# A change to a kernel

A Trainium2 kernel in raw Bass. Each change is traced through the code before it is run; then its result is given, and at the end why.

## The inputs

From the reference program:

~~~python
kernel_name = 'mk_seq_postln_d2_jaxref_r8_02b5e2'
~~~

The reference program's inputs, by name, type and shape:

~~~text
L0_attn_x: float32 [4, 256, 256]
L0_attn_wq: float32 [256, 256]
L0_attn_wk: float32 [256, 256]
L0_attn_wv: float32 [256, 256]
L0_attn_wo: float32 [256, 256]
L0_attn_fq1_w: float32 [16, 16]
L0_attn_fq1_b: float32 [16]
L0_attn_fq2_w: float32 [16, 16]
L0_attn_fq2_b: float32 [16]
L0_attn_fk1_w: float32 [16, 16]
L0_attn_fk1_b: float32 [16]
L0_attn_fk2_w: float32 [16, 16]
L0_attn_fk2_b: float32 [16]
L0_attn_norm_w: float32 [16]
L0_ffn_W_gate: float32 [16, 256]
L0_ffn_W_qkv: float32 [768, 256]
L1_attn_qkv_w: float32 [6144, 256]
L1_attn_out_w: float32 [256, 2048]
L1_attn_gate_w: float32 [2048, 256]
L1_attn_norm_w: float32 [2048]
L1_ffn_norm1_w: float32 [256]
L1_ffn_norm2_w: float32 [256]
L1_ffn_wq: float32 [256, 2048]
L1_ffn_wk: float32 [256, 512]
L1_ffn_wv: float32 [256, 512]
L1_ffn_wo: float32 [2048, 256]
L1_ffn_gate_w: float32 [256, 8]
L1_ffn_w1: float32 [8, 256, 512]
L1_ffn_w3: float32 [8, 256, 512]
L1_ffn_w2: float32 [8, 512, 256]
~~~

## The kernel

This version passes the check below. Parts that the changes do not touch are left out, as marked.

~~~python
from contextlib import ExitStack
import numpy as np
import concourse.bass as bass
from concourse import mybir
F32 = mybir.dt.float32
F32R = mybir.dt.float32r
BF16 = mybir.dt.bfloat16
ALU = mybir.AluOpType
ACT = mybir.ActivationFunctionType
X = mybir.AxisListType.X
P = 128
LEAD = 8
EPS = 1e-5
BATCH, SEQ, D = 4, 256, 256
TOK = BATCH * SEQ
NT = TOK // P
KD = D // P
TPB = SEQ // P
CAUSAL = 384
H0, HD0 = 16, 16
H1, HD1 = 32, 64
PAIRS = H1 // 2
HQ, HKV, HDQ = 16, 4, 128
GROUP = HQ // HKV
EXPERTS, FF = 8, 512
# ... lines 26 to 31 left out
class Core:
    def __init__(self, nc, dram, out, ctx):
        self.nc, self.dram, self.out, self.ctx = nc, dram, out, ctx
        self.ps = ctx.enter_context(nc.psum_tensor("ps", [P, 8, 512], F32))
# ... lines 36 to 39 left out
        self.ident = self.consts[:, C_IDENT:C_IDENT + P]
        self.tri = self.consts[:, C_TRI:C_TRI + CAUSAL]
        self.parity = self.consts[:, C_PAR:C_PAR + 2]
        self.iota = self.consts[:, C_IOTA:C_IOTA + 16]
        self.ident16 = self.tile(ctx, "ident16", [P, P], BF16)
        self.neg16 = self.tile(ctx, "neg16", [P, CAUSAL], BF16)
# ... lines 46 to 48 left out
        self.scratch = self.tile(ctx, "scratch", [P, NT, D])
# ... lines 50 to 55 left out
    def tile(self, ctx, name, shape, dt=F32):
        return ctx.enter_context(self.nc.sbuf_tensor(name, shape, dt))
    def sems(self, ctx, prefix, names):
        return [self.ctx.enter_context(self.nc.semaphore(f"{prefix}_{n}")) for n in names.split()]
    def cleared_sems(self, names):
        return [self.spent.pop(0) for _ in names.split()]
def give_lead(eng, sems):
    for s in sems:
        eng.sem_inc(s, LEAD)
def need(eng, sem, value):
    if value > 0:
        eng.wait_ge(sem, value)
class Chain:
    def __init__(self, eng, sem, base=0):
        self.eng, self.sem, self.base, self.n = eng, sem, base, 0
    def __call__(self, ins):
        self.n += 1
        ins.then_inc(self.sem, 1)
        self.eng.wait_ge(self.sem, self.base + self.n)
# ... lines 75 to 82 left out
def keep_warm(c, pe, out, n):
    for _ in range(n):
        pe.matmul(out, c.warm16[:, 0:P], c.warm16[:, 0:out.shape[1]], start=True, stop=True)
def layer0_linear_attention(c):
    nc, ps = c.nc, c.ps
    QUADS = 4
    KEPT = 5
    ROWS = 32
    with ExitStack() as ctx:
        def sb(name, shape, dt=F32):
            return c.tile(ctx, "a_" + name, shape, dt)
# ... lines 94 to 99 left out
        q_all = sb("q_all", [P, KD, TOK])
# ... lines 101 to 106 left out
        o_sb = sb("o_sb", [P, 2, 512])
# ... lines 108 to 113 left out
        pe_sems = p_ps, map_ps, s_ps, pv_ps, o_turned, on_turned, wo_ps = c.sems(ctx, "a", "p_ps map_ps s_ps pv_ps o_turned on_turned wo_ps")
        dve_sems = x_split, w_hi, w_split, made16, f_ready, sm_ready, sum_ready, var_ready, r_ready, on_ready, y_ready, bias_ready = c.sems(
            ctx, "a", "x_split w_hi w_split made16 f_ready sm_ready sum_ready var_ready r_ready on_ready y_ready bias_ready")
        act_sems = x_hi, p_ready, second_ready, o_ready, sq_ready, sd_ready, oT_ready = c.sems(
# ... lines 118 to 133 left out
        def _(sp):
# ... lines 135 to 146 left out
        def _(pool):
# ... lines 148 to 153 left out
        def _(dve):
# ... lines 155 to 169 left out
            def masks(b, quad):
                n = QUADS * b + quad
                dve.wait_ge(s_ps, n + 1)
                need(dve, pv_ps, n - KEPT + 1)
                for two in range(2):
                    dve.tensor_tensor(s_m[:, n % KEPT, 2 * two:2 * two + 2, :], ps[:, 2 + 2 * two:4 + 2 * two, 0:CAUSAL],
                                      c.tri.unsqueeze(1).broadcast_to((P, 2, CAUSAL)), ALU.mult).then_inc(sm_ready, 1)
# ... lines 177 to 190 left out
            def add(b):
# ... lines 192 to 225 left out
        def _(act):
# ... lines 227 to 230 left out
            def projected(n):
                kind, half, m = order[n]
                act.wait_ge(p_ps, n + 1)
                if kind == V:
                    dst = v_all[:, 4 * half + 2 * m:4 * half + 2 * m + 2, :].rearrange("p t d -> p (t d)")
                else:
                    dst = (q_all, k_all)[kind][:, m, half * 512:(half + 1) * 512]
# ... lines 238 to 287 left out
        def _(pe):
            def project(n):
# ... lines 290 to 299 left out
                else:
                    cols, tok = slice(m * P, (m + 1) * P), slice(half * 512, (half + 1) * 512)
# ... lines 302 to 312 left out
            def scores(b, quad):
                par, m = quad // 2, quad % 2
                n = QUADS * b + quad
                tok, late = slice(b * SEQ, (b + 1) * SEQ), slice(b * SEQ + P, (b + 1) * SEQ)
                if n == 0:
                    pe.wait_ge(f_ready, seconds(len(mapped)))
                need(pe, sm_ready, 2 * n)
                groups = [(ps[:, 2 + g, :], slice(ROWS * g, ROWS * (g + 1))) for g in range(4)]
                for bank, rows in groups:
                    pe.matmul(bank[:, 0:SEQ], k_map[rows, m, b * SEQ:b * SEQ + P], q_par[rows, par, m, tok], start=True, stop=True)
                for bank, rows in groups:
                    mm = pe.matmul(bank[:, SEQ:CAUSAL], k_map[rows, m, late], q_par[rows, par, m, late], start=True, stop=True)
                mm.then_inc(s_ps, 1)
            def values(b, quad):
                par, m = quad // 2, quad % 2
                n = QUADS * b + quad
                pe.wait_ge(p_ready, 9 + b)
                if quad == 0:
                    need(pe, on_ready, TPB * b)
                if quad == 2:
                    need(pe, oT_ready, b)
                pe.wait_ge(sm_ready, 2 * n + 2)
                out = ps[:, 6 + quad // 2, quad % 2 * SEQ:(quad % 2 + 1) * SEQ]
                heads = [(out[ROWS * g:ROWS * g + HD0, :], slice((8 * m + 2 * g + par) * HD0, (8 * m + 2 * g + par + 1) * HD0)) for g in range(4)]
                for g, (o, h) in enumerate(heads):
                    pe.matmul(o, v_all[:, TPB * b, h], s_m[:, n % KEPT, g, 0:SEQ], start=True, stop=False)
                for g, (o, h) in enumerate(heads):
                    mm = pe.matmul(o[:, P:SEQ], v_all[:, TPB * b + 1, h], s_m[:, n % KEPT, g, SEQ:CAUSAL], start=False, stop=True)
                mm.then_inc(pv_ps, 1)
            def turn(b):
                pe.wait_ge(o_ready, 2 * b + 2)
                for t in range(TPB):
                    for j in range(QUADS):
                        mm = pe.transpose(ps[:, 6 + t, j * P:(j + 1) * P], o_sb[:, j // 2, j % 2 * SEQ + t * P:j % 2 * SEQ + (t + 1) * P], c.ident)
                    mm.then_inc(o_turned, 1)
            def turn_back(b):
                pe.wait_ge(on_ready, TPB * (b + 1))
# ... lines 350 to 373 left out
            pe.wait_ge(p_ready, 12)
# ... lines 375 to 399 left out
def normalise(c, tag, src, dst, rms=False, turned=None, weight=None, store=False, following=None, rms_too=None):
    nc, ps = c.nc, c.ps
    with ExitStack() as ctx:
        def sb(name, shape, dt=F32):
            return c.tile(ctx, f"{tag}_{name}", shape, dt)
# ... lines 405 to 414 left out
        if not c.norm_sems:
            c.norm_sems = c.sems(ctx, "norm", names)
# ... lines 417 to 420 left out
        def _(pool):
# ... lines 422 to 424 left out
        def _(sp):
# ... lines 426 to 429 left out
            if store:
                for t in range(NT):
                    sp.wait_ge(n_ready, so["n_ready"] + t + 1)
                    sp.dma_start(c.out[:, t, :], dst[:, t, :]).then_inc(stored, 16)
                sp.wait_ge(stored, so["stored"] + 16 * NT)
        @block.vector
        def _(dve):
            if rms:
                dve.wait_ge(stat_done, so["stat_done"] + NT)
                dve.tensor_scalar(var[:], sd[:], 1.0 / D, EPS, ALU.mult, ALU.add).then_inc(var_ready, 1)
            else:
# ... lines 441 to 446 left out
                dve.tensor_scalar(var[:], mv[:, :, 1], EPS, None, ALU.add).then_inc(var_ready, 1)
            dve.wait_ge(sd_ready, so["sd_ready"] + 1)
            dve.reciprocal(rstd[:], sd[:]).then_inc(rstd_ready, 1)
            dve.wait_ge(rstd_ready, so["rstd_ready"] + 1)
            if rms_too is not None:
# ... lines 452 to 456 left out
                dve.tensor_scalar(rstd2[:], var[:], EPS, None, ALU.add).then_inc(var_ready, 1)
                dve.wait_ge(sd_ready, so["sd_ready"] + 2)
                dve.reciprocal(rstd2[:], sd[:]).then_inc(rstd_ready, 1)
# ... lines 460 to 464 left out
            for t in range(NT if rms_too is None else 0):
                if rms:
                    dve.tensor_scalar(dst[:, t, :], src[:, t, :], rstd[:, t:t + 1], None, ALU.mult).then_inc(n_ready, 1)
                else:
                    dve.tensor_scalar(dst[:, t, :], src[:, t, :], mv[:, t, 0:1], rstd[:, t:t + 1], ALU.subtract, ALU.mult).then_inc(n_ready, 1)
            if turned in ("split", "both"):
                for n in range(4):
                    half, k = n // 2, n % 2
                    dve.wait_ge(hi_ready, so["hi_ready"] + n + 1)
                    cols = slice(half * 512, (half + 1) * 512)
                    if weight is None:
                        dve.tensor_tensor(c.xTl[:, k, cols], ps[:, n, :], c.xTh[:, k, cols].bitcast(F32), ALU.subtract).then_inc(lo_ready, 1)
                    else:
                        dve.scalar_tensor_tensor(c.xTl[:, k, cols], ps[:, n, :], wcol[:, k:k + 1], c.xTh[:, k, cols].bitcast(F32),
                                                 ALU.mult, ALU.subtract).then_inc(lo_ready, 1)
        @block.scalar
        def _(act):
# ... lines 482 to 488 left out
            if rms_too is not None:
                act.wait_ge(var_ready, so["var_ready"] + 2)
                act.activation(sd[:], rstd2[:], ACT.Sqrt).then_inc(sd_ready, 1)
                for t in range(NT):
                    act.activation(dst[:, t, :], src[:, t, :], ACT.Identity, scale=rstd[:, t:t + 1], bias=shift[:, t:t + 1])
            if weight is not None:
                act.wait_ge(w_in, so["w_in"] + 16)
            for n in range(4 if turned else 0):
                half, k = n // 2, n % 2
                act.wait_ge(turn_ps, so["turn_ps"] + n + 1)
                if turned == "both":
                    act.activation(c.xT[:, k, half * 512:(half + 1) * 512], ps[:, n, :], ACT.Copy)
                to = (c.xT if turned == "whole" else c.xTh)[:, k, half * 512:(half + 1) * 512]
                if weight is None:
                    act.activation(to, ps[:, n, :], ACT.Copy).then_inc(hi_ready, 1)
                else:
                    act.activation(to, ps[:, n, :], ACT.Copy, scale=wcol[:, k:k + 1]).then_inc(hi_ready, 1)
        @block.tensor
        def _(pe):
            if turned:
                keep_warm(c, pe, ps[:, 7, :], 20)
            for n in range(4 if turned else 0):
                half, k = n // 2, n % 2
                pe.wait_ge(n_ready, so["n_ready"] + 4 * half + 4)
                for t in range(4):
                    mm = pe.transpose(ps[:, n, t * P:(t + 1) * P], (dst if rms_too is None else rms_too)[:, 4 * half + t, k * P:(k + 1) * P], c.ident)
                mm.then_inc(turn_ps, 1)
            if turned:
                keep_warm(c, pe, ps[:, 7, :], 10)
        raised = {"stat_done": NT, "mean_done": 0 if rms else NT, "var_ready": 2 if rms_too is not None else 1,
                  "sd_ready": 2 if rms_too is not None else 1, "rstd_ready": 5 if rms_too is not None else 1,
                  "n_ready": NT,
                  "w_in": 16 if weight is not None else 0, "turn_ps": 4 if turned else 0, "hi_ready": 4 if turned else 0,
                  "lo_ready": 4 if turned in ("split", "both") else 0, "stored": 16 * NT if store else 0}
        c.norm_counts = {n: so[n] + raised[n] for n in raised}
# ... lines 524 to 533 stand in the diff
        wh, wl = c.wh_gated, c.wl_gated
# ... lines 535 to 562 stand in the diff
                sp.sem_clear(sem)
# ... lines 564 to 589 stand in the diff
            dve.tensor_tensor(top, emax, erec, ALU.mult)
            link(dve.tensor_tensor(eq, e, wide(emax), ALU.is_equal))
            link(dve.scalar_tensor_tensor(cand, eq, -16.0, c.iota.unsqueeze(1).broadcast_to((P, NT, H0)), ALU.mult, ALU.add))
# ... lines 593 to 761 stand in the diff
        def sb(name, shape, dt=F32):
            return c.tile(ctx, "d_" + name, shape, dt)
        self.c = c
        self.stage = sb("stage", [P, self.PROJ + D + 1])
        self.wh = sb("wh", [P, KD, 3 * P], F32R)
        self.wl = sb("wl", [P, KD, 3 * P], F32R)
        self.stage_v = sb("stage_v", [P, KD, 2, P])
        self.wvh = sb("wvh", [P, KD, 2, P], F32R)
        self.wvl = sb("wvl", [P, KD, 2, P], F32R)
        self.wo = sb("wo", [P, D])
        self.wo_hi = sb("wo_hi", [P, D], F32R)
        self.wo_lo = sb("wo_lo", [P, D], F32R)
        self.nought = sb("nought", [P, 1])
        self.qk_in, self.g_in, self.v_in, self.o_in, self.zeroed = c.sems(ctx, "d", "qk_in g_in v_in o_in zeroed")
        self.qk_high, self.qk_split, self.g_high, self.g_split, self.v_high, self.v_split, self.o_scaled, self.o_high, self.o_split = c.sems(
            ctx, "d", "qk_high qk_split g_high g_split v_high v_split o_scaled o_high o_split")
    def projections(self, tile, cols):
        return tile.rearrange("p (k n) -> p k n", k=KD)[:, :, cols]
    def load_qk(self, sp, n):
        cols = slice(0, 2 * P)
        source = self.projections(self.c.dram["w_decay"][n % PAIRS][:, 0:self.PROJ], cols)
        sp.dma_start(self.projections(self.stage[:, 0:self.PROJ], cols), source).then_inc(self.qk_in, 16)
    def load_g(self, sp, n):
        cols = slice(2 * P, 3 * P)
        source = self.projections(self.c.dram["w_decay"][n % PAIRS][:, 0:self.PROJ], cols)
        sp.dma_start(self.projections(self.stage[:, 0:self.PROJ], cols), source).then_inc(self.g_in, 16)
    def load_v(self, sp, n):
        for j in range(2):
            source = self.projections(self.c.dram["w_decay"][(2 * n + j) % PAIRS][:, 0:self.PROJ], slice(3 * P, 4 * P))
            sp.dma_start(self.stage_v[:, :, j, :], source).then_inc(self.v_in, 16)
    def load_o(self, sp, n):
        sp.dma_start(self.stage[:, self.PROJ:], self.c.dram["w_decay"][n % PAIRS][:, self.PROJ:]).then_inc(self.o_in, 16)
    def split_qk(self, pool, n):
# ... lines 795 to 797 left out
        pool.tensor_tensor(wh, qk, self.nought[:].unsqueeze(1).broadcast_to((P, KD, 2 * P)), ALU.add).then_inc(self.qk_high, 1)
        pool.wait_ge(self.qk_high, n + 1)
        pool.tensor_tensor(wl, qk, wh.bitcast(F32), ALU.subtract).then_inc(self.qk_split, 1)
    def split_g(self, pool, n):
# ... lines 802 to 804 left out
        pool.tensor_tensor(wh, g, self.nought[:].unsqueeze(1).broadcast_to((P, KD, P)), ALU.add).then_inc(self.g_high, 1)
        pool.wait_ge(self.g_high, n + 1)
        pool.tensor_tensor(wl, g, wh.bitcast(F32), ALU.subtract).then_inc(self.g_split, 1)
    def split_v(self, pool, n):
        stage, wh, wl = (t[:].rearrange("p k j n -> p (k j n)") for t in (self.stage_v, self.wvh, self.wvl))
        pool.wait_ge(self.v_in, 32 * (n + 1))
        pool.tensor_tensor(wh, stage, self.nought[:].broadcast_to((P, KD * 2 * P)), ALU.add).then_inc(self.v_high, 1)
        pool.wait_ge(self.v_high, n + 1)
        pool.tensor_tensor(wl, stage, wh.bitcast(F32), ALU.subtract).then_inc(self.v_split, 1)
    def split_o(self, pool, n):
        wo, norm_w = self.stage[:, self.PROJ:self.PROJ + D], self.stage[:, self.PROJ + D:].broadcast_to((P, D))
        pool.wait_ge(self.o_in, 16 * (n + 1))
        pool.tensor_tensor(self.wo[:], wo, norm_w, ALU.mult).then_inc(self.o_scaled, 1)
        pool.wait_ge(self.o_scaled, n + 1)
        pool.tensor_tensor(self.wo_hi[:], self.wo[:], self.nought[:].broadcast_to((P, D)), ALU.add).then_inc(self.o_high, 1)
        pool.wait_ge(self.o_high, n + 1)
        pool.tensor_tensor(self.wo_lo[:], self.wo[:], self.wo_hi[:].bitcast(F32), ALU.subtract).then_inc(self.o_split, 1)
    def high_o(self, act, n):
        act.wait_ge(self.o_in, 16 * (n + 1))
        act.activation(self.wo_hi[:], self.stage[:, self.PROJ:self.PROJ + D], ACT.Copy, scale=self.stage[:, self.PROJ + D:]).then_inc(self.o_high, 1)
# ... lines 825 to 840 left out
def layer1_decay_attention(c, pre, following):
    nc, ps = c.nc, c.ps
    HALF = TOK // 2
    STEPS = 2 * PAIRS
    with ExitStack() as ctx:
        def sb(name, shape, dt=F32):
            return c.tile(ctx, "d_" + name, shape, dt)
# ... lines 848 to 850 left out
        decay = sb("decay", [P, 2, CAUSAL])
        q_T = sb("q_T", [P, HALF])
# ... lines 853 to 855 left out
        s_m = sb("s_m", [P, 2, 4, CAUSAL])
        sq = sb("sq", [P, HALF])
        sq_sum = sb("sq_sum", [P, TOK])
# ... lines 859 to 864 left out
        (decay_in,) = c.sems(ctx, "d", "decay_in")
        qk_ps, v_ps, g_ps, s_ps, pv_ps, op_ps, ss_ps = c.sems(ctx, "d", "qk_ps v_ps g_ps s_ps pv_ps op_ps ss_ps")
        sm_ready, og_ready, out_lo, qk_lo, var_ready, rs_ready = c.sems(ctx, "d", "sm_ready og_ready out_lo qk_lo var_ready rs_ready")
        qk_out, v_out, g_out, out_hi, qk_hi, sq_ready, acc_out, sd_ready = c.sems(ctx, "d", "qk_out v_out g_out out_hi qk_hi sq_ready acc_out sd_ready")
        sq_added, zeros = c.sems(ctx, "d", "sq_added zeros")
# ... lines 870 to 872 left out
        def _(sp):
# ... lines 874 to 878 left out
            for s in range(STEPS):
                if s + 2 < STEPS:
# ... lines 881 to 895 left out
        def _(pool):
# ... lines 897 to 901 left out
            for s in range(STEPS + 1):
# ... lines 903 to 911 left out
                if s >= 1:
                    cols = slice((s - 1) // PAIRS * HALF, ((s - 1) // PAIRS + 1) * HALF)
                    pool.wait_ge(sq_ready, s)
                    pool.tensor_tensor(sq_sum[:, cols], sq_sum[:, cols], sq[:], ALU.add).then_inc(sq_added, 1)
        @block.vector
        def _(dve):
            def low_queries(s):
                dve.wait_ge(qk_hi, 2 * s + 1)
                dve.tensor_tensor(q_lo, q_T[:], q_hi.bitcast(F32), ALU.subtract).then_inc(qk_lo, 1)
# ... lines 921 to 923 left out
            def mask(s, b):
                dve.wait_ge(s_ps, 2 * s + b + 1)
# ... lines 926 to 928 left out
                dve.tensor_tensor(s_m[:, s % 2, 2 * b:2 * b + 2, :], ps[:, 2 + 2 * b:4 + 2 * b, 0:CAUSAL], decay[:], ALU.mult).then_inc(sm_ready, 1)
            def gate_out(s):
                dve.wait_ge(pv_ps, s + 1)
                dve.wait_ge(g_out, s + 1)
                need(dve, out_hi, s)
                dve.scalar_tensor_tensor(gated[:], gate[:, s % 2, :], 1.0, ps[:, VALUES_OF, :], ALU.add, ALU.mult).then_inc(og_ready, 1)
# ... lines 935 to 938 left out
            def variance(half):
                cols = slice(4 * half, 4 * half + 4)
                dve.wait_ge(ss_ps, half + 1)
                dve.tensor_scalar(stat[:, 0, cols], ps[:, 3, 0:4], 1.0 / (H1 * HD1), EPS, ALU.mult, ALU.add).then_inc(var_ready, 1)
            def scale(half):
                cols = slice(4 * half, 4 * half + 4)
# ... lines 945 to 979 left out
        def _(act):
# ... lines 981 to 990 left out
            def root(half):
                cols = slice(4 * half, 4 * half + 4)
# ... lines 993 to 1032 left out
        def _(pe):
# ... lines 1034 to 1047 left out
            def values_in(j):
# ... lines 1049 to 1053 left out
                for t in (2 * b, 2 * b + 1):
                    cols = slice(first + t * P, first + (t + 1) * P)
# ... lines 1056 to 1062 left out
            def scores(s):
                pe.wait_ge(qk_lo, 2 * s + 2)
                pe.wait_ge(v_out, s + 1)
                for b in range(2):
                    heads = [(ps[:, 2 + 2 * b + h, :], slice(h * HD1, (h + 1) * HD1)) for h in range(2)]
                    queries, late = slice(b * SEQ, (b + 1) * SEQ), slice(b * SEQ + P, (b + 1) * SEQ)
                    for n, (k, q) in enumerate(((k_hi, q_lo), (k_lo, q_hi), (k_hi, q_hi))):
                        for bank, rows in heads:
                            pe.matmul(bank[:, 0:SEQ], k[rows, b, :], q[rows, queries], start=(n == 0), stop=(n == 2))
                    for bank, rows in heads:
                        mm = pe.matmul(bank[:, SEQ:CAUSAL], k_T[rows, late], q_T[rows, late], start=True, stop=True)
                    mm.then_inc(s_ps, 1)
            def values(s):
                need(pe, sq_ready, s)
                pe.wait_ge(v_out, 2 * (s // 2) + 2)
                for b in range(2):
                    pe.wait_ge(sm_ready, 2 * s + b + 1)
                    outs = [ps[r:r + HD1, VALUES_OF, b * SEQ:(b + 1) * SEQ] for r in (0, HD1)]
                    for n, out in enumerate(outs):
                        pe.matmul(out, v[:, s // 2 % 2, TPB * b, s % 2, n * HD1:(n + 1) * HD1], s_m[:, s % 2, 2 * b + n, 0:SEQ], start=True, stop=False)
                    for n, out in enumerate(outs):
                        mm = pe.matmul(out[:, P:SEQ], v[:, s // 2 % 2, TPB * b + 1, s % 2, n * HD1:(n + 1) * HD1], s_m[:, s % 2, 2 * b + n, SEQ:CAUSAL], start=False, stop=True)
                mm.then_inc(pv_ps, 1)
# ... lines 1086 to 1124 left out
        def sb(name, shape, dt=F32):
            return c.tile(ctx, "e_" + name, shape, dt)
# ... lines 1127 to 1149 left out
def layer1_grouped_attention(c, pre, spent):
    nc, ps = c.nc, c.ps
    PIECES = 1 + GROUP
    with ExitStack() as ctx:
        def sb(name, shape, dt=F32):
            return c.tile(ctx, "e_" + name, shape, dt)
# ... lines 1156 to 1162 left out
        q_T = sb("q_T", [P, 2, TOK])
        by_cos = sb("by_cos", [P, 2, 512])
        by_sin = sb("by_sin", [P, 2, 512])
        neg_max = sb("neg_max", [P, 4, 2])
        sums = sb("sums", [P, 4, 2])
        rsum = sb("rsum", [P, 4, 2])
        probs = sb("probs", [P, 4, CAUSAL])
        probsT = sb("probsT", [P, 2, CAUSAL])
        o_hi = sb("o_hi", [P, 2, SEQ], F32R)
        o_lo = sb("o_lo", [P, 2, SEQ], F32R)
        table = sb("table", [P, 1])
        stage_in, wo_in = c.sems(ctx, "e", "stage_in wo_in")
        pe_sems = proj_ps, v_ps, s_ps, t_ps, pv_ps, wo_ps = c.sems(ctx, "e", "proj_ps v_ps s_ps t_ps pv_ps wo_ps")
        dve_sems = w_hi, w_split, turned_ps, nm_ready, rs_ready, v_copied, pT_ready, wo_high, wo_split, o_low = c.sems(
            ctx, "e", "w_hi w_split turned_ps nm_ready rs_ready v_copied pT_ready wo_high wo_split o_low")
        act_sems = v_ready, p_ready, o_high = c.sems(ctx, "e", "v_ready p_ready o_high")
        pool_sems = roped, pn_ready = c.sems(ctx, "e", "roped pn_ready")
        block = ctx.enter_context(nc.Block())
        ITEMS = GROUP * BATCH
# ... lines 1182 to 1187 left out
        at = {key: n for n, key in enumerate(ring)}
# ... lines 1189 to 1206 left out
        def _(sp):
# ... lines 1208 to 1215 left out
        def _(pool):
            give_lead(pool, pool_sems)
            def rotate(key, count, slot):
                pool.wait_ge(turned_ps, count)
                dst = k_T[:, half_of(key)] if key[0] == "k" else q_T[:, key[1] // 2 % 2, half_of(key)]
# ... lines 1221 to 1236 left out
        def _(dve):
# ... lines 1238 to 1400 left out
TILE = 256
TILES = (2 * TOK + EXPERTS * (TILE - 1)) // TILE
SLOTS = TILES * TILE
# ... lines 1404 to 1406 left out
        def sb(name, shape, dt=F32):
            return c.tile(ctx, "f_" + name, shape, dt)
        self.c = c
        self.rows = c.nc.dram_tensor("slot_rows", (SLOTS, D), F32).ap()
# ... lines 1411 to 1430 left out
def layer1_experts(c, pre):
    nc, ps = c.nc, c.ps
    W1, W3, W2, WC = pre.W1, pre.W3, pre.W2, pre.WC
    FT = FF // P
    PARTS = (slice(W1, W3), slice(W3, W2), slice(W2, WC))
    GATHERS = 4
    with ExitStack() as ctx:
        def sb(name, shape, dt=F32):
            return c.tile(ctx, "f_" + name, shape, dt)
# ... lines 1440 to 1445 left out
        earlier = sb("earlier", [P, EXPERTS + 1, EXPERTS])
# ... lines 1447 to 1450 left out
        picked = sb("picked", [P, 2, NT, EXPERTS])
# ... lines 1452 to 1456 left out
        table = sb("table", [P, 1])
# ... lines 1458 to 1460 left out
        rows = sb("rows", [P, TILES, 2, D])
# ... lines 1462 to 1476 left out
        z_ps, lg_ps, rank_ps, t_ps, a_ps, b_ps, y_ps = c.cleared_sems("z_ps lg_ps rank_ps t_ps a_ps b_ps y_ps")
        chain, hot_ready, slots_ready, expert_ready, d_ready, p_ready, w_split, x_low, h_ready, lo_ready, y_out, var_ready, rstd_ready, n_ready = c.cleared_sems(
            "chain hot_ready slots_ready expert_ready d_ready p_ready w_split x_low h_ready lo_ready y_out var_ready rstd_ready n_ready")
        z_copied, ex_ready, w_high, x_high, silu_ready, hi_ready, sd_ready = c.cleared_sems("z_copied ex_ready w_high x_high silu_ready hi_ready sd_ready")
# ... lines 1481 to 1705 left out
            def turn(j):
                rows_landed(pe, j)
                need(pe, x_low, KD * (j - 1))
                for k in range(KD):
                    for h in range(2):
                        at = k * TILE + h * P
                        mm = pe.transpose(ps[:, 6 + j % 2, at:at + P], rows[:, j, h, k * P:(k + 1) * P], c.ident)
                mm.then_inc(t_ps, 1)
# ... lines 1714 to 1762 left out
    ident = np.eye(P)
# ... lines 1764 to 1768 left out
    par = np.stack([(np.arange(P) // HD0 % 2 == n) * float(HD0) ** -0.5 for n in range(2)], axis=1)
    iota = np.tile(np.arange(16.0), (P, 1))
# ... lines 1771 to 1838 left out
~~~

## The check

Each version is built for the chip and then run in the instruction-level simulator with its race detector on. The run must end, and the outputs must be finite and agree with the reference within bounds. A version can fail by a data race, a semaphore race, a deadlock, NaN or inf, wrong values, a read of memory that it has not written, or a refusal by the build. The simulator fills memory that was never written with NaN and refuses most reads of bytes that still belong to an earlier tile. The race detector takes semaphore waits and drains, with what follows from them, as order. Queue order serves between TensorE's matmuls and transposes, except in the row-tile case below; on another engine it does not order a compute instruction's write after an earlier compute instruction's read, whatever the distance. It also counts as data races, when nothing orders them, two engines on one PSUM bank and 32-partition quadrant, reads included; two matmuls from different row tiles of one tiling mode into one bank and quadrant; and two Pool instructions in which different Q7 cores both read or both write the same 16 partitions, the cores being counted from each operand's start partition. A wait on an engine's compute instruction covers its earlier compute instructions. Most reads of SBUF or PSUM bytes last written under another tensor's name are refused, padding included.

## Change 1, to the kernel above

~~~diff
--- before.py
+++ after.py
@@ -524,10 +524,12 @@
 def layer0_gated_attention(c, following):
     nc, ps = c.nc, c.ps
     QKV = 3 * D
-    SLOTS = 2
-    ITEMS = SLOTS * H0
-    QUADS = ITEMS // 4
-    PAD = 32
+    ROWS = PAD = 32
+    SPREAD = P + HD0
+    PER = H0 // 2
+    STEPS = BATCH * PER
+    QUADS = STEPS // 2
+    KEPT, KEPT_T = 3, 4
     with ExitStack() as ctx:
         def sb(name, shape, dt=F32):
             return c.tile(ctx, "g_" + name, shape, dt)
@@ -535,28 +537,32 @@
         z_T = sb("z_T", [H0, TOK])
         gate = sb("gate", [P, 6, NT, H0])
         gstat = sb("gstat", [P, 6, NT])
-        picked = sb("picked", [P, 2, H0, HD0])
-        k_tok = sb("k_tok", [P, NT, HD0])
-        v_pad = sb("v_pad", [P, NT, PAD])
-        k_pad = c.scratch[:].rearrange("p t (a n) -> p t a n", a=2)
-        k_rows = sb("k_rows", [P, 8, TOK])
+        picked = sb("picked", [P, 2, 2, H0, HD0])
+        kv_tok = sb("kv_tok", [P, NT, 2, PAD])
+        k_pad = sb("k_pad", [P, NT, 2 * SPREAD])
+        k_par = sb("k_par", [P, 2, TOK])
         q_all = c.xT
-        q_T = sb("q_T", [P, SLOTS, KD, SEQ])
-        v_seq = sb("v_seq", [P, SLOTS, TPB, PAD])
-        neg_max = sb("neg_max", [P, 4, 2])
-        probs = sb("probs", [P, 4, CAUSAL])
-        probsT = sb("probsT", [P, 8, CAUSAL])
+        neg_max = sb("neg_max", [P, 4, 2, 2])
+        probs = sb("probs", [P, KEPT, 2, CAUSAL])
+        probsT = sb("probsT", [P, KEPT_T, 2, CAUSAL])
         o_sb = sb("o_sb", [P, 2, 512])
         o_tok = sb("o_tok", [P, 2, H0, HD0])
         rsum = sb("rsum", [P, 2, H0])
-        table = sb("table", [P, 1])
-        pool_sems = (padded,) = c.sems(ctx, "g", "padded")
-        pe_sems = z_ps, lg_ps, kv_ps, q_ps, kT_ps, s_ps, t_ps, pv_ps, o_turned = c.sems(
+        (padded,) = c.sems(ctx, "g", "padded")
+        z_ps, lg_ps, kv_ps, q_ps, kT_ps, s_ps, t_ps, pv_ps, o_turned = c.sems(
             ctx, "g", "z_ps lg_ps kv_ps q_ps kT_ps s_ps t_ps pv_ps o_turned")
-        dve_sems = z_ready, picked_ps, k_ready, copied, nm_ready, pT_ready, rs_ready, o_scaled, kT_copied, chain = c.sems(
-            ctx, "g", "z_ready picked_ps k_ready copied nm_ready pT_ready rs_ready o_scaled kT_copied chain")
-        act_sems = z_copied, e_ready, q_ready, kT_ready, p_ready, o_ready = c.sems(ctx, "g", "z_copied e_ready q_ready kT_ready p_ready o_ready")
+        z_ready, picked_ps, kv_ready, nm_ready, pT_ready, rs_ready, o_scaled, chain = c.sems(
+            ctx, "g", "z_ready picked_ps kv_ready nm_ready pT_ready rs_ready o_scaled chain")
+        z_copied, e_ready, q_ready, k_ready, kT_ready, p_ready, o_ready = c.sems(
+            ctx, "g", "z_copied e_ready q_ready k_ready kT_ready p_ready o_ready")
         block = ctx.enter_context(nc.Block())
+        def banks(n):
+            return 2 * (n % 2)
+        def heads(n):
+            quad, par = n % PER // 2, n % 2
+            return [(4 * quad + par, par, 2 * (quad % 2), quad // 2), (4 * quad + par + 2, par, 2 * (quad % 2) + 1, quad // 2)]
+        def out_bank(b, t):
+            return ps[:, 0 if b == BATCH - 1 and t == 1 else 7, :]
         @block.sync
         def _(sp):
             for sem in c.spent:
@@ -564,26 +570,23 @@
             following.load(sp)
         @block.gpsimd
         def _(pool):
-            give_lead(pool, pool_sems)
-            pool.memset(c.scratch[:], 0.0).then_inc(padded, 1)
-            pool.memset(v_pad[:], 0.0).then_inc(padded, 1)
-            pool.wait_ge(padded, LEAD + 2)
-            pool.memset(v_pad[:, :, HD0:HD0 + 1], 1.0).then_inc(padded, 1)
-            pool.memset(k_rows[:], 0.0).then_inc(padded, 1)
+            pool.memset(kv_tok[:], 0.0).then_inc(padded, 1)
+            pool.memset(k_pad[:], 0.0).then_inc(padded, 1)
+            pool.wait_ge(padded, 1)
+            pool.memset(kv_tok[:, :, 1, HD0:HD0 + 1], 1.0).then_inc(padded, 1)
             following.prepare(pool)
         @block.vector
         def _(dve):
-            give_lead(dve, dve_sems)
-            link = Chain(dve, chain, LEAD)
+            link = Chain(dve, chain)
             z, e, cand, one_hot, top_hot, eq = (gate[:, n] for n in range(6))
             nmax, esum, emax, erec, top, first = (gstat[:, n] for n in range(6))
             def wide(a):
                 return a.unsqueeze(2).broadcast_to((P, NT, H0))
-            dve.wait_ge(lg_ps, LEAD + 1)
+            dve.wait_ge(lg_ps, 1)
             logits = ps[:, 0, 0:NT * H0].rearrange("p (t h) -> p t h", t=NT)
             link(dve.tensor_reduce(nmax, logits, X, ALU.max, negate=True))
             dve.tensor_tensor(z, logits, wide(nmax), ALU.add).then_inc(z_ready, 1)
-            dve.wait_ge(e_ready, LEAD + 1)
+            dve.wait_ge(e_ready, 1)
             dve.tensor_reduce(esum, e, X, ALU.add)
             link(dve.tensor_reduce(emax, e, X, ALU.max))
             link(dve.reciprocal(erec, esum))
@@ -593,169 +596,183 @@
             link(dve.tensor_reduce(first, cand, X, ALU.min))
             link(dve.tensor_tensor(one_hot, cand, wide(first), ALU.is_equal))
             link(dve.tensor_tensor(top_hot, one_hot, wide(top), ALU.mult))
-            dve.wait_ge(padded, LEAD + 3)
+            dve.wait_ge(padded, 3)
+            def pick(t):
+                dve.wait_ge(kv_ps, t + 1)
+                kv = ps[:, 5 + t % 3, :].rearrange("p (a h d) -> p a h d", a=2, h=H0)
+                for a, hot in enumerate((one_hot, top_hot)):
+                    mul = dve.tensor_tensor(picked[:, t % 2, a], kv[:, a], hot[:, t, :].unsqueeze(2).broadcast_to((P, H0, HD0)), ALU.mult)
+                mul.then_inc(picked_ps, 1)
+            def gather(t):
+                dve.wait_ge(picked_ps, t + 1)
+                dve.tensor_reduce(kv_tok[:, t, :, 0:HD0], picked[:, t % 2].rearrange("p a h d -> p a d h"), X, ALU.add).then_inc(kv_ready, 1)
+            def maxima(n):
+                dve.wait_ge(s_ps, n + 1)
+                need(dve, p_ready, n - 3)
+                pair = ps[:, banks(n):banks(n) + 2, :]
+                dve.tensor_reduce(neg_max[:, n % 4, 0], pair[:, :, 0:P], X, ALU.max, negate=True).then_inc(nm_ready, 1)
+                dve.tensor_reduce(neg_max[:, n % 4, 1], pair[:, :, P:CAUSAL], X, ALU.max, negate=True).then_inc(nm_ready, 1)
+            def copy_turned(n):
+                dve.wait_ge(t_ps, n + 1)
+                need(dve, pv_ps, (n - KEPT_T) // 2 + 1)
+                dve.tensor_copy(probsT[:, n % KEPT_T], ps[:, 4:6, 0:CAUSAL]).then_inc(pT_ready, 1)
+            def outputs(b, t):
+                seq = TPB * b + t
+                turned = out_bank(b, t).rearrange("p (h r) -> p h r", h=H0)
+                dve.wait_ge(o_turned, seq + 1)
+                dve.reciprocal(rsum[:, t, :], turned[:, :, HD0]).then_inc(rs_ready, 1)
+                dve.wait_ge(rs_ready, seq + 1)
+                dve.tensor_tensor(o_tok[:, t], turned[:, :, 0:HD0], rsum[:, t, :].unsqueeze(2).broadcast_to((P, H0, HD0)), ALU.mult).then_inc(o_scaled, 1)
+                dve.wait_ge(o_scaled, seq + 1)
+                dve.tensor_tensor(c.y[:, seq, :], o_tok[:, t].rearrange("p h d -> p (h d)"), c.x[:, seq, :], ALU.add)
             for t in range(NT):
-                dve.wait_ge(kv_ps, LEAD + t + 1)
-                kv = ps[:, 5 + t % 3, :].rearrange("p (a h d) -> p a h d", a=2, h=H0)
-                dve.tensor_tensor(picked[:, 0], kv[:, 0], one_hot[:, t, :].unsqueeze(2).broadcast_to((P, H0, HD0)), ALU.mult)
-                dve.tensor_tensor(picked[:, 1], kv[:, 1], top_hot[:, t, :].unsqueeze(2).broadcast_to((P, H0, HD0)), ALU.mult).then_inc(picked_ps, 1)
-                dve.wait_ge(picked_ps, LEAD + t + 1)
-                dve.tensor_reduce(v_pad[:, t, 0:HD0], picked[:, 1].rearrange("p h d -> p d h"), X, ALU.add)
-                link(dve.tensor_reduce(k_tok[:, t, :], picked[:, 0].rearrange("p h d -> p d h"), X, ALU.add))
-                for par in range(2):
-                    dst = k_pad[:, t, par, :].rearrange("p (g r) -> p g r", g=4)[:, :, par * HD0:(par + 1) * HD0]
-                    dve.tensor_copy(dst, k_tok[:, t, :].unsqueeze(1).broadcast_to((P, 4, HD0))).then_inc(k_ready, 1)
-            dve.wait_ge(padded, LEAD + 4)
-            for n in range(4):
-                half, par = n // 2, n % 2
-                dve.wait_ge(kT_ps, LEAD + n + 1)
-                for g in range(2, 4) if half else ():
-                    rows = slice(32 * g, 32 * g + 32)
-                    dve.tensor_copy(k_rows[rows, 2 * g + par, half * 512:(half + 1) * 512], ps[rows, 1 + n, :]).then_inc(kT_copied, 1)
-            with dve.Fori(0, BATCH // SLOTS) as i:
-                dve.wait_ge(pv_ps, LEAD + QUADS * i)
-                for u in range(SLOTS):
-                    s = SLOTS * i + u
-                    dve.tensor_scalar(q_T[:, u], q_all[:, :, bass.ds(s * SEQ, SEQ)], 1.0, None, ALU.mult)
-                    dve.tensor_scalar(v_seq[:, u], v_pad[:, bass.ds(s * TPB, TPB), :], 1.0, None, ALU.mult).then_inc(copied, 1)
-                for n in range(ITEMS + 9):
-                    if n < ITEMS:
-                        dve.wait_ge(s_ps, LEAD + ITEMS * i + n + 1)
-                        dve.wait_ge(p_ready, LEAD + ITEMS * i + n - 3)
-                        dve.tensor_reduce(neg_max[:, n % 4, 0:1], ps[:, n % 3, 0:P], X, ALU.max, negate=True)
-                        dve.tensor_reduce(neg_max[:, n % 4, 1:2], ps[:, n % 3, P:CAUSAL], X, ALU.max, negate=True).then_inc(nm_ready, 1)
-                    m = n - 3
-                    if 0 <= m < ITEMS:
-                        dve.wait_ge(t_ps, LEAD + ITEMS * i + m + 1)
-                        dve.wait_ge(pv_ps, LEAD + QUADS * i + m // 4 - 1)
-                        dve.tensor_copy(probsT[:, m % 8, :], ps[:, 3 + m % 2, 0:CAUSAL]).then_inc(pT_ready, 1)
-                    for u in range(SLOTS):
-                        for t, at in enumerate((22, 24)):
-                            if n == H0 * u + at:
-                                seq = TPB * (SLOTS * i + u) + t
-                                turned = ps[:, 5, :].rearrange("p (h r) -> p h r", h=H0)
-                                dve.wait_ge(o_turned, LEAD + seq + 1)
-                                dve.reciprocal(rsum[:, t, :], turned[:, :, HD0]).then_inc(rs_ready, 1)
-                                dve.wait_ge(rs_ready, LEAD + seq + 1)
-                                dve.tensor_tensor(o_tok[:, t], turned[:, :, 0:HD0], rsum[:, t, :].unsqueeze(2).broadcast_to((P, H0, HD0)), ALU.mult).then_inc(o_scaled, 1)
-                                dve.wait_ge(o_scaled, LEAD + seq + 1)
-                                tile = bass.ds(seq, 1)
-                                dve.tensor_tensor(c.y[:, tile, :], o_tok[:, t].rearrange("p h d -> p (h d)").unsqueeze(1), c.x[:, tile, :], ALU.add)
+                pick(t)
+                gather(t)
+            for n in range(STEPS + 2):
+                if n >= 2:
+                    copy_turned(n - 2)
+                if n < STEPS:
+                    maxima(n)
+                for b in range(BATCH - 1):
+                    if n in (PER * b + 12, PER * b + 14):
+                        outputs(b, (n - PER * b - 12) // 2)
+            for t in range(TPB):
+                outputs(BATCH - 1, t)
         @block.scalar
         def _(act):
-            give_lead(act, act_sems)
             for n in range(2):
-                act.wait_ge(z_ps, LEAD + n + 1)
+                act.wait_ge(z_ps, n + 1)
                 act.activation(z_T[:, n * 512:(n + 1) * 512], ps[0:H0, 5 + n, :], ACT.Copy).then_inc(z_copied, 1)
-            act.wait_ge(z_ready, LEAD + 1)
+            act.wait_ge(z_ready, 1)
             act.activation(gate[:, 1], gate[:, 0], ACT.Exp).then_inc(e_ready, 1)
             for n in range(4):
-                act.wait_ge(q_ps, LEAD + n + 1)
+                act.wait_ge(q_ps, n + 1)
                 act.activation(q_all[:, n // 2, n % 2 * 512:(n % 2 + 1) * 512], ps[:, 1 + n, :], ACT.Copy, scale=float(HD0) ** -0.5).then_inc(q_ready, 1)
-            act.wait_ge(padded, LEAD + 4)
-            for n in range(4):
-                half, par = n // 2, n % 2
-                act.wait_ge(kT_ps, LEAD + n + 1)
-                for g in range(2 if half else 4):
-                    rows = slice(32 * g, 32 * g + 32)
-                    act.activation(k_rows[rows, 2 * g + par, half * 512:(half + 1) * 512], ps[rows, 1 + n, :], ACT.Copy).then_inc(kT_ready, 1)
-            with act.Fori(0, BATCH // SLOTS) as i:
-                act.activation(table[:], c.iota[:, 0:1], ACT.Exp)
-                for n in range(ITEMS + 5):
-                    if n < ITEMS:
-                        act.wait_ge(nm_ready, LEAD + ITEMS * i + n + 1)
-                        act.wait_ge(t_ps, LEAD + ITEMS * i + n - 3)
-                        for b, cols in enumerate((slice(0, P), slice(P, CAUSAL))):
-                            ex = act.activation(probs[:, n % 4, cols], ps[:, n % 3, cols], ACT.Exp, bias=neg_max[:, n % 4, b:b + 1])
-                        ex.then_inc(p_ready, 1)
-                    for u in range(SLOTS):
-                        for half, at in enumerate((12, 20)):
-                            if n == H0 * u + at:
-                                act.wait_ge(pv_ps, LEAD + QUADS * i + 4 * u + 2 * half + 2)
-                                act.wait_ge(o_turned, LEAD + TPB * (SLOTS * i + u))
-                                act.activation(o_sb[:, half, :], ps[:, 6 + half, :], ACT.Copy).then_inc(o_ready, 1)
+            def spread_keys(t):
+                act.wait_ge(kv_ready, t + 1)
+                dst = k_pad[:, t].rearrange("p (a n) -> p a n", a=2)[:, :, 0:P].rearrange("p a (g r) -> p a g r", g=4)[:, :, :, 0:HD0]
+                for par in range(2):
+                    act.activation(dst[:, par], kv_tok[:, t, 0, 0:HD0].unsqueeze(1).broadcast_to((P, 4, HD0)), ACT.Copy).then_inc(k_ready, 1)
+            def turned_keys(half, par):
+                act.wait_ge(kT_ps, 2 * half + par + 1)
+                act.activation(k_par[:, par, half * 512:(half + 1) * 512], ps[:, 7 if half else 2 + par, :], ACT.Copy).then_inc(kT_ready, 1)
+            def exps(n):
+                need(act, t_ps, n - KEPT + 1)
+                for t, cols in enumerate((slice(0, P), slice(P, CAUSAL))):
+                    act.wait_ge(nm_ready, 2 * n + t + 1)
+                    for i in range(2):
+                        ex = act.activation(probs[:, n % KEPT, i, cols], ps[:, banks(n) + i, cols], ACT.Exp, bias=neg_max[:, n % 4, t, i:i + 1])
+                ex.then_inc(p_ready, 1)
+            def copy_out(half):
+                act.wait_ge(pv_ps, 2 * half + 2)
+                need(act, o_turned, half // 2 * TPB)
+                act.activation(o_sb[:, half % 2, :], ps[:, 6, :], ACT.Copy).then_inc(o_ready, 1)
+            for t in range(4):
+                spread_keys(t)
+            for par in range(2):
+                turned_keys(0, par)
+            for t in range(4, NT):
+                spread_keys(t)
+            for n in range(STEPS):
+                exps(n)
+                if n in (3, 5):
+                    turned_keys(1, (n - 3) // 2)
+                if n >= 6 and (n - 6) % 4 == 0:
+                    copy_out((n - 6) // 4)
+            copy_out(2 * BATCH - 1)
         @block.tensor
         def _(pe):
-            give_lead(pe, pe_sems)
             for n in range(2):
                 half = slice(n * 512, (n + 1) * 512)
                 split_product(pe, ps[0:H0, 5 + n, :], lambda k: wh[:, k, QKV:], lambda k: wl[:, k, QKV:],
                               lambda k: c.xTh[:, k, half], lambda k: c.xTl[:, k, half], range(KD)).then_inc(z_ps, 1)
             for n in range(4):
                 if n == 1:
-                    pe.wait_ge(z_copied, LEAD + 2)
+                    pe.wait_ge(z_copied, 2)
                     for t in range(NT):
                         mm = pe.transpose(ps[:, 0, t * H0:(t + 1) * H0], z_T[:, t * P:(t + 1) * P], c.ident[0:H0, 0:H0])
                     mm.then_inc(lg_ps, 1)
                 m, half = n // 2, slice(n % 2 * 512, (n % 2 + 1) * 512)
                 split_product(pe, ps[:, 1 + n, :], lambda k: wh[:, k, m * P:(m + 1) * P], lambda k: wl[:, k, m * P:(m + 1) * P],
                               lambda k: c.xTh[:, k, half], lambda k: c.xTl[:, k, half], range(KD)).then_inc(q_ps, 1)
+            def turn_keys(half, par):
+                pe.wait_ge(k_ready, 2 * 4 * (half + 1))
+                if half and par:
+                    pe.wait_ge(kT_ready, 2 * half + 1)
+                for tile in range(4):
+                    mm = pe.transpose(ps[:, 7 if half else 2 + par, tile * P:(tile + 1) * P], k_pad[:, 4 * half + tile, par * P:(par + 1) * P], c.ident)
+                mm.then_inc(kT_ps, 1)
+            def masks(n):
+                need(pe, p_ready, n - 1)
+                for i in range(2):
+                    pe.matmul(ps[:, banks(n) + i, 0:CAUSAL], c.ident16[:], c.neg16[:], start=True, stop=False)
+            def turn(n):
+                pe.wait_ge(p_ready, n + 1)
+                need(pe, pT_ready, n)
+                for i in range(2):
+                    for k in range(3):
+                        mm = pe.transpose(ps[:, 4 + i, k * P:(k + 1) * P], probs[:, n % KEPT, i, k * P:(k + 1) * P], c.ident)
+                mm.then_inc(t_ps, 1)
+            def scores(n):
+                at = n // PER * SEQ
+                pair = [(ps[:, banks(n) + i, :], slice(ROWS * g, ROWS * (g + 1)), par, m) for i, (_, par, g, m) in enumerate(heads(n))]
+                for bank, rows, par, m in pair:
+                    pe.matmul(bank[:, P:CAUSAL], q_all[rows, m, at + P:at + SEQ], k_par[rows, par, at:at + SEQ], start=False, stop=False)
+                for bank, rows, par, m in pair:
+                    mm = pe.matmul(bank[:, 0:P], q_all[rows, m, at:at + P], k_par[rows, par, at:at + P], start=False, stop=True)
+                mm.then_inc(s_ps, 1)
+            def values(quad):
+                pe.wait_ge(pT_ready, 2 * quad + 2)
+                need(pe, o_ready, quad // 2)
+                b = quad // 4
+                out = ps[:, 6, quad % 2 * SEQ:(quad % 2 + 1) * SEQ]
+                kept = [((2 * quad + q % 2) % KEPT_T, q // 2) for q in range(4)]
+                for q, (slot, i) in enumerate(kept):
+                    pe.matmul(out[PAD * q:PAD * (q + 1), :], kv_tok[:, TPB * b, 1, :], probsT[:, slot, i, 0:SEQ], start=True, stop=False)
+                for q, (slot, i) in enumerate(kept):
+                    mm = pe.matmul(out[PAD * q:PAD * (q + 1), P:SEQ], kv_tok[:, TPB * b + 1, 1, :], probsT[:, slot, i, SEQ:CAUSAL],
+                                   start=False, stop=True)
+                mm.then_inc(pv_ps, 1)
+            def turn_outputs(b, t):
+                pe.wait_ge(o_ready, 2 * b + 2)
+                need(pe, o_scaled, TPB * b + (0 if b == BATCH - 1 else t))
+                for j in range(4):
+                    mm = pe.transpose(out_bank(b, t)[:, j * P:(j + 1) * P], o_sb[:, j // 2, j % 2 * SEQ + t * P:j % 2 * SEQ + (t + 1) * P], c.ident)
+                mm.then_inc(o_turned, 1)
             for t in range(NT):
                 tok = slice(t * P, (t + 1) * P)
                 if t >= 3:
-                    pe.wait_ge(picked_ps, LEAD + t - 2)
+                    pe.wait_ge(picked_ps, t - 2)
                 split_product(pe, ps[:, 5 + t % 3, :], lambda k: c.xTh[:, k, tok], lambda k: c.xTl[:, k, tok],
                               lambda k: wh[:, k, D:QKV], lambda k: wl[:, k, D:QKV], range(KD)).then_inc(kv_ps, 1)
-                if t >= NT - 2:
-                    half = t - (NT - 2)
-                    pe.wait_ge(q_ready, LEAD + 4)
-                    if half:
-                        keep_warm(c, pe, ps[:, 0, :], 20)
-                    pe.wait_ge(k_ready, LEAD + NT * (half + 1))
+                if t == NT - 2:
+                    pe.wait_ge(q_ready, 4)
                     for par in range(2):
-                        for tile in range(4):
-                            mm = pe.transpose(ps[:, 1 + 2 * half + par, tile * P:(tile + 1) * P], k_pad[:, 4 * half + tile, par, :], c.ident)
-                        mm.then_inc(kT_ps, 1)
-            keep_warm(c, pe, ps[:, 0, :], 8)
-            pe.wait_ge(kT_ready, LEAD + 12)
-            pe.wait_ge(kT_copied, LEAD + 4)
-            pe.wait_ge(picked_ps, LEAD + NT)
-            with pe.Fori(0, BATCH // SLOTS) as i:
-                def scores(n):
-                    u, h = n // H0, n % H0
-                    m, rows = h // 8, k_rows[:, h % 8, :]
-                    bank = ps[:, n % 3, :]
-                    if h == 0:
-                        pe.wait_ge(copied, LEAD + SLOTS * i + u + 1)
-                    pe.wait_ge(p_ready, LEAD + ITEMS * i + (n - 2 if n >= 3 else 0))
-                    pe.matmul(bank[:, 0:CAUSAL], c.ident16[:], c.neg16[:], start=True, stop=False)
-                    pe.matmul(bank[:, 0:P], q_T[:, u, m, 0:P], rows[:, bass.ds((SLOTS * i + u) * SEQ, P)], start=False, stop=False)
-                    pe.matmul(bank[:, P:CAUSAL], q_T[:, u, m, P:SEQ], rows[:, bass.ds((SLOTS * i + u) * SEQ, SEQ)], start=False, stop=True).then_inc(s_ps, 1)
-                def turn(n):
-                    pe.wait_ge(p_ready, LEAD + ITEMS * i + n + 1)
-                    pe.wait_ge(pT_ready, LEAD + ITEMS * i + n - 1)
-                    for b in range(3):
-                        mm = pe.transpose(ps[:, 3 + n % 2, b * P:(b + 1) * P], probs[:, n % 4, b * P:(b + 1) * P], c.ident)
-                    mm.then_inc(t_ps, 1)
-                def values(quad):
-                    u, j = quad // 4, quad % 4
-                    pe.wait_ge(pT_ready, LEAD + ITEMS * i + 4 * quad + 4)
-                    if j % 2 == 0:
-                        pe.wait_ge(o_ready, LEAD + 2 * (SLOTS * i + u) + j // 2 - 1)
-                    out = ps[:, 6 + j // 2, j % 2 * SEQ:(j % 2 + 1) * SEQ]
-                    for q in range(4):
-                        pe.matmul(out[PAD * q:PAD * (q + 1), :], v_seq[:, u, 0, :], probsT[:, (4 * quad + q) % 8, 0:SEQ], start=True, stop=False)
-                    for q in range(4):
-                        mm = pe.matmul(out[PAD * q:PAD * (q + 1), P:SEQ], v_seq[:, u, 1, :], probsT[:, (4 * quad + q) % 8, SEQ:CAUSAL],
-                                       start=False, stop=True)
-                    mm.then_inc(pv_ps, 1)
-                def turn_outputs(u, t):
-                    pe.wait_ge(o_ready, LEAD + 2 * (SLOTS * i + u) + 2)
-                    pe.wait_ge(o_scaled, LEAD + TPB * (SLOTS * i + u) + t)
-                    for j in range(4):
-                        mm = pe.transpose(ps[:, 5, j * P:(j + 1) * P], o_sb[:, j // 2, j % 2 * SEQ + t * P:j % 2 * SEQ + (t + 1) * P], c.ident)
-                    mm.then_inc(o_turned, 1)
-                keep_warm(c, pe, ps[:, 2, :], 8)
-                for n in range(ITEMS + 9):
-                    if n < ITEMS:
-                        scores(n)
-                    if 2 <= n < ITEMS + 2:
-                        turn(n - 2)
-                    if n >= 7 and (n - 7) % 4 == 0 and (n - 7) // 4 < QUADS:
-                        values((n - 7) // 4)
-                    for u in range(SLOTS):
-                        if n - H0 * u in (21, 23):
-                            turn_outputs(u, (n - H0 * u - 21) // 2)
+                        turn_keys(0, par)
+            pe.wait_ge(kT_ready, 2)
+            for n in range(STEPS + 2):
+                if n < STEPS:
+                    masks(n)
+                if n == 2:
+                    pe.wait_ge(picked_ps, NT)
+                if n >= 2:
+                    turn(n - 2)
+                if n in (3, 5):
+                    turn_keys(1, (n - 3) // 2)
+                if n == PER * 2:
+                    pe.wait_ge(kT_ready, 4)
+                for b in range(BATCH - 1):
+                    if n in (PER * b + 12, PER * b + 14):
+                        turn_outputs(b, (n - PER * b - 12) // 2)
+                if n < STEPS:
+                    scores(n)
+                if n >= 4 and n % 2 == 0:
+                    values((n - 4) // 2)
+            keep_warm(c, pe, ps[:, 1, :], 4)
+            values(QUADS - 1)
+            keep_warm(c, pe, ps[:, 1, :], 4)
+            for t in range(TPB):
+                turn_outputs(BATCH - 1, t)
 class DecayWeights:
     PROJ = KD * 4 * P
     def __init__(self, c, ctx):
~~~

### Trace

1. The hunks, in order.
- Constants: `SPREAD` = 144, `PER` = 8, `STEPS` = 32, `QUADS` = 16, `KEPT` = 3, `KEPT_T` = 4.
- Tiles and semaphores: new `kv_tok` [P,8,2,32], `k_pad` [P,8,288], `k_par` [P,2,1024]; reshaped `picked`, `neg_max`, `probs`, `probsT`. `k_rows`, `q_T`, `v_seq` and `table` go. `kv_ready` is added, `k_ready` moves to ScalarE. `banks(n)` gives 0 or 2; `out_bank` gives 7, or 0 for the last tile.
- Pool: three memsets on `padded`, no lead. VectorE drops `LEAD`.
- VectorE: `pick`, `gather`, `maxima`, `copy_turned`, `outputs`, unrolled; `nm_ready` rises twice per step.
- ScalarE: `spread_keys`, `turned_keys`, `exps`, `copy_out`.
- TensorE: `turn_keys` (banks 2, 3, 7), `masks` and `scores` (0-3), `turn` (4, 5), `values` (6), `turn_outputs` (7, 0).

2. Space. `k_rows` (32 KiB per partition) and `q_T` (4 KiB) leave. `k_pad` (9216 B), `k_par` (8192 B) and 3072 B more of `probs` arrive, and `probsT` stays at 8 × 384 words. The total shrinks.

3. First writers. Pool zeroes all of `kv_tok` and `k_pad`, waits `padded` ≥ 1, then writes the ones column (3). VectorE waits `padded` ≥ 3 before `gather`. ScalarE writes `k_pad` after `kv_ready` ≥ t+1, which follows that wait. `k_par` tokens 0:512 are read after `pe.wait_ge(kT_ready, 2)`. Tokens 512: are first read at n = 16, behind `kT_ready` ≥ 4. No unwritten byte is read.

4. Key layout. Par 0 lands at columns 32g..32g+15. Par 1 lands at 144+32g, and g = 3 ends at 255. `turn_keys` reads `par * P:(par + 1) * P`, so par 1 has the key at 16+32g of its window and zeros elsewhere. For step n, head = 4·quad+par+2i, `g` = 2·(quad%2)+i, `m` = quad//2. At n = 3 (quad 1, par 1) the heads are 5 and 7, rows 64:96 and 96:128, upper halves, which matches. In `values`, q maps to step 2·quad+q%2 and i = q//2, so head 4·quad+q. The indices agree.

5. `picked[:, t % 2]`: does `pick(2)` overwrite slot 0 while `gather(0)` reads it? `gather(1)` waits `picked_ps` ≥ 2, raised by `pick(1)`, which covers the earlier `gather(0)`. The same holds up to t = 7.

6. Banks before the loop.
- Banks 5 and 6 are rewritten after `z_copied` ≥ 2.
- t = 7 writes bank 6 after `picked_ps` ≥ 5, the end of `pick(4)`.
- `turn_keys(0, ·)` writes 2 and 3 after `q_ready` ≥ 4 and `k_ready` ≥ 8.
- `masks(0)` writes 0 and 1. The logits reads are covered by `picked_ps`, the query copy by `q_ready`.
- `masks(1)` writes 2 and 3 after `kT_ready` ≥ 2.
- `turn(0)` and later users of banks 4 to 7 follow `picked_ps` ≥ 8.

Each of these has its wait.

7. Row tiles in `scores`. The two heads of a step use different row tiles and different banks, `banks(n) + i`. Step n+2 reuses the banks with other rows, but `need(pe, p_ready, n - 1)` in `masks` puts the whole earlier step before it.

8. `maxima` against `exps`, step 0. VectorE issues two reduces after `s_ps` ≥ 1:
`tensor_reduce(neg_max[:, n % 4, 0], pair[:, :, 0:P], ...).then_inc(nm_ready, 1)` gives 1, and
`tensor_reduce(neg_max[:, n % 4, 1], pair[:, :, P:CAUSAL], ...).then_inc(nm_ready, 1)` gives 2.
`pair` is banks 0 and 1 on all 128 partitions. ScalarE, for t = 0, runs `act.wait_ge(nm_ready, 2 * n + t + 1)`, a wait for 1. It then reads `ps[:, 0, 0:128]` and `ps[:, 1, 0:128]`.

Is the second reduce ordered against those two activations? The second reduce waits on nothing from ScalarE: `need(dve, p_ready, n - 3)` concerns step n−4 and is skipped at n = 0. ScalarE's other wait, `need(act, t_ps, n - KEPT + 1)`, is skipped at n = 0. Later it names `turn(n-3)`, which does not follow `maxima(n)`. The wait for 2 comes only after the t = 0 activations. The removed code raised `nm_ready` once, on the second reduce, so both reduces came first.

The columns are disjoint and both accesses are reads. The Trainium skill, "PSUM — Partial Sum Buffer", states that two engines on one bank and quadrant collide, read against read and at disjoint columns included. The check counts the same. At n = 15 the wait is 31 against a reduce raising 32 on banks 2 and 3, and at n = 31 it is 63 against 64. The pair is unordered at every step, first on banks 0 and 1 at step 0.

9. Ring slots.
- `neg_max` slot n%4: `maxima(4)` waits `p_ready` ≥ 1.
- `probs` slot n%3: `exps(3)` waits `t_ps` ≥ 1.
- Banks 4 and 5: `turn(n)` waits `pT_ready` ≥ n.
- `probsT` slot n%4: `copy_turned(4)` and `(5)` wait `pv_ps` ≥ 1, and `(31)` waits 14, which is `values(13)`, the reader of step 27.

All four match the last reader.

10. Bank 6 and `o_sb`. `copy_out(0)` waits `pv_ps` ≥ 2, and `values(2)` waits `o_ready` ≥ 1. The odd quad's `start=True` clears bits only after the even quad's group has finished. `copy_out(2)` waits `o_turned` ≥ 2 before it rewrites `o_sb[:, 0]`.

11. Bank 7. `turn_keys(1, 1)` waits `kT_ready` ≥ 3. `turn_outputs(0, 0)` waits `o_ready` ≥ 2, raised after `turned_keys(1, 1)` on ScalarE. `turn_outputs(0, 1)` waits `o_scaled` ≥ 1. For b = 3 both tiles wait 6 and use banks 7 and 0. Bank 0 and the `keep_warm` bank 1 are free once `turn(31)` has waited `p_ready` ≥ 32. In `outputs`, the `rs_ready` wait covers the earlier read of `o_tok[:, t]`.

12. Cycles. `values(1)` at TensorE n = 6 needs `copy_turned(3)`, at VectorE n = 5, which needs `turn(3)` at TensorE n = 5. `turn_outputs(0, 1)` at n = 14 needs `outputs(0, 0)`, behind `maxima(12)`, whose scores were issued at n = 12. `pv_ps` reaches 15 in the loop and 16 after it, as `copy_out(7)` needs. No wait asks for more than is raised. Each semaphore has one incrementing engine, and with the loops unrolled `need` skips non-positive values, so the lead is not missed.

13. Operands. Pool touches SBUF only. Each VectorE instruction has at most one PSUM input. Matmul outputs stay within 384 columns of one bank, and row and column tiles start at multiples of 32. The dtype of `c.xT` and the body of `split_product` are left out.

14. Weighing. Layout, first writes, slot reuse and counts close. The one fault is in step 8: ScalarE's first exponentials and VectorE's second reduce read banks 0 and 1 with no order between them. It stands on every schedule, from step 0 of the attention loop. The forecast is a data race, a PSUM bank conflict.

Verdict before the run: it fails with a data race (chance of passing: 4 in 100).

### Result

The version failed with a data race.

~~~text
PsumBankConflict: PSUM bank conflict (core 0): Activation READ(ps) and the earlier DVE READ(ps) both use PSUM bank 0, partitions 0-31, and nothing orders them: the earlier instruction is DVE instruction #147 and engine Activation is only synchronized with DVE instructions through #146.
Prior Instruction I-1205 : DVE TensorReduce out=[dt.float32@g_neg_max_set+2:[[16, 128], [1, 2]]] in=[dt.float32@ps_set+128:[[4096, 128], [512, 2], [1, 256]]] op=AluOpType.max axis=AxisListType.X negate=True  update:S[g_nm_ready]++1
Current Instruction I-1512 : ACT Activation wait:S[g_nm_ready]>=1 out=[dt.float32@g_probs_set:[[2304, 128], [1, 128]]] in=[dt.float32@ps_set:[[4096, 128], [1, 128]], dt.float32@g_neg_max_set:[[16, 128], [1, 1]], 1, 0] func=ActivationFunctionType.Exp 
  F
~~~

## Trying a fix

Step 8 found it: I-1205, DVE #147, is step 0's second reduce, and I-1512 is ScalarE's first exponential, whose `nm_ready` wait for 1 reaches only #146. ScalarE must wait for both reduces; one wait line supplies that and leaves every count alone.

~~~diff
--- before.py
+++ after.py
@@ -660,5 +660,5 @@
                 need(act, t_ps, n - KEPT + 1)
                 for t, cols in enumerate((slice(0, P), slice(P, CAUSAL))):
-                    act.wait_ge(nm_ready, 2 * n + t + 1)
+                    act.wait_ge(nm_ready, 2 * n + 2)
                     for i in range(2):
                         ex = act.activation(probs[:, n % KEPT, i, cols], ps[:, banks(n) + i, cols], ACT.Exp, bias=neg_max[:, n % 4, t, i:i + 1])
~~~

Both passes of `exps(n)` now wait for 2n+2, the second reduce's increment, so no exponential shares a bank with an unordered reduce. The largest wait is 64, and 64 is raised. No cycle appears, because `maxima(n)` issues its second reduce without waiting on `exps(n)`. Space is unchanged. What remains is a fault hidden behind the first, in left-out lines or numerical bounds; steps 9 to 12 show none. Chance of passing: 88 in 100.

The patched version passed the check.

The run confirms that ordering both reduces before the exponentials removes the reported pair, and that no second fault shows; the patched version was not run on a chip. I-1512 is the first exponential of the attention loop, not ScalarE's first: `act.activation(gate[:, 1], gate[:, 0], ACT.Exp)` is issued before it. The patch cures the fault. It gives up the overlap of step n's second reduce with its first exponentials, which the shared banks forbid. The separate increment on the first reduce no longer releases anything early, and the second pass repeats the same wait; both could be tidied.

## Why change 1 failed

The rule comes from the message and from the Trainium skill, "PSUM — Partial Sum Buffer": two engines may not use one bank and 32-partition quadrant at once, read against read and disjoint columns included. The kernel before the change also had both engines read the score bank, but it raised `nm_ready` once, on the second reduce.

A chip would be harmed whenever the two reads overlap in time: that page reports the `PSUM_COLLISION` error, status 1004, and mostly wrong data for colliding readers. Not run on a chip.

The trace in hindsight. Step 8 decided it, with the right pair, bank, step and rule; its counts (1 against 2, 31 against 32, 63 against 64) hold.

Step 4 is false in "head 4·quad+q": `quad` in `values` runs to 15, so the head is 4·(quad % 4)+q. Step 13 is false in "within 384 columns": `keep_warm(c, pe, ps[:, 1, :], 4)` writes 512, still one bank. Neither touched the verdict.

Step 13's "Pool touches SBUF only" did not cover `following.prepare(pool)`, whose body is left out, as are the body of `split_product` and the dtype of `c.xT`. The patched version keeps those lines, so the build and simulator accept them. The trace named no second fault, and the run of the patched version showed none.

To carry over. When a change adds an earlier increment so that a consumer on another engine can start sooner, list the PSUM banks and quadrants that the producer's remaining instructions still touch. If the consumer reads or writes one of them, even at other columns, something must order the two accesses: a wait of the consumer that reaches the producer's last access there, or a wait that holds the producer's access until the consumer is done.
